# A change to a kernel

A Trainium2 kernel in raw Bass. Each change is traced through the code before it is run; then its result is given, and at the end why.

## The inputs

From the reference program:

~~~python
kernel_name = 'mk_flamingo_gated_d1_seqx_r8_ec5a22'
~~~

The reference program's inputs, by name, type and shape:

~~~text
x: float32 [8, 128, 512]
ctx_4096: float32 [8, 128, 512]
pos_BxS2: int32 [8, 128]
mask_BxSxS2_ik0: int32 [8, 128, 128]
g_xattn: float32 [1]
g_ffn: float32 [1]
L0_xattn_Wq: float32 [512, 4096]
L0_xattn_Wk: float32 [512, 1024]
L0_xattn_Wv: float32 [512, 1024]
L0_xattn_Wo: float32 [4096, 512]
L0_ffn_gate_w: float32 [513, 3]
L0_ffn_gate_b: float32 [3]
L0_ffn_w1: float32 [3, 512, 512]
L0_ffn_b1: float32 [3, 512]
L0_ffn_w2: float32 [3, 512, 512]
L0_ffn_b2: float32 [3, 512]
~~~

## The kernel

This version passes the check below. Parts that the changes do not touch are left out, as marked.

~~~python
from contextlib import ExitStack
import concourse.bass as bass
from concourse import mybir
ALU = mybir.AluOpType
ACT = mybir.ActivationFunctionType
AX = mybir.AxisListType
F32 = mybir.dt.float32
F32R = mybir.dt.float32r
I32 = mybir.dt.int32
P = 128
B = 8
E = 512
EC = E // P
H, KVH, D = 32, 8, 128
# ... lines 15 to 18 left out
NX = 3
# ... lines 20 to 23 left out
UNITS = KVH * B
# ... lines 25 to 29 left out
LAG_S, LAG_P, LAG_Y = 5, 6, 7
# ... lines 31 to 42 left out
W_PER = 2 * EC
W_B = 4 * EC
W_C = W_B + KVH * W_PER
Q_AT = 18
W_A = W_B + EC
AHEAD = 2
W_DVE = 2 * EC
EXPERT_ORDER = ((0, 0), (0, 1), (0, 2), (1, 0), (1, 1), (1, 2))
W_D = W_A + KVH * W_PER
W_END = W_C + len(EXPERT_ORDER) * EC
EXPERT_BLOCK = (0, 1, 4, 2, 3, 5)
NDENSE = 2
DENSE = [(b, e) for e in range(NX) for b in range(NDENSE)]
ITEMS = ([(slot, b) for slot in range(2) for b in range(NDENSE)] +
         [(1, b) for b in range(NDENSE, B)] + [(0, b) for b in range(NDENSE, B)])
CHOSEN = 2 * NDENSE
SLOT_EXPERTS = ((0, 1), (2, 1))
def build(nc, x, ctx_in, pos, mask, g_xattn, g_ffn, Wq, Wk, Wv, Wo, gate_w, gate_b, w1, b1, w2, b2,
          rope_rows, k_scratch, v_scratch, out):
    with ExitStack() as stack:
# ... lines 63 to 73 left out
        xacc = sb("xacc", [P, B, E])
# ... lines 75 to 97 left out
        gwm = sb("gwm", [P, 2, NX])
        b1c = sb("b1c", [P, NX, EC])
        absum = sb("absum", [P, B])
        coef = sb("coef", [P, B, NX])
        pick_row = sb("pick_row", [P, 4, B], I32)
# ... lines 103 to 155 left out
        f1, f2, f_acc, f_bias = sem("f1"), sem("f2"), sem("f_acc"), sem("f_bias")
# ... lines 157 to 172 left out
        def both(j):
            slot, b = ITEMS[j]
            if j < CHOSEN:
                return [dense_at[e][b] for e in SLOT_EXPERTS[slot]]
# ... lines 177 to 180 left out
        b1row = [rope4[:, e, :] for e in range(NX)]
        b2row = [rows[:, e, :] for e in range(NX)]
        unread = rope4[:, NX, :]
        (text, vision, ratio, exp_sum0, logit_max0, exp_inv0, weight1, weight2, spare, pair_inv, top
         ) = [scores[:, n * B:(n + 1) * B] for n in range(11)]
        part = scores[:, 11 * B:14 * B].rearrange("p (b e) -> p b e", e=NX)
        ge = scores[:, 14 * B:17 * B].rearrange("p (b e) -> p b e", e=NX)
        logit_sum, logit, exps, score = [scores[:, n * B:(n + 2 * NX) * B].rearrange("p (t b e) -> p t b e", t=2, e=NX)
# ... lines 189 to 201 left out
        assert len(w_chunks) == W_B
# ... lines 203 to 216 left out
        def project(pe, bank_, stationary, moving, ready=None):
            for c in range(EC):
                if ready is not None:
                    ready(c)
# ... lines 221 to 224 left out
        def project_tile(pe, bank_, weights, h, source, half, ready=None):
            for c in range(EC):
                if ready is not None:
                    ready(c)
# ... lines 229 to 254 left out
        def stored_all(slot, until):
            return 16 * [slot_a(m)[0] for m in range(until)].count(slot)
        def staging(slot):
            if slot < 3:
                return split[:, slot, :, :]
            return kv[:, 2 * (slot - 3):2 * (slot - 2), :, :].rearrange("p n k d -> p n (k d)")
# ... lines 261 to 274 left out
        def store(sp, m):
            keys, half, k, n = tile_a(m)
            slot, _ = slot_a(m)
# ... lines 278 to 282 left out
            sp.dma_start(dst, staging(slot).bitcast(F32)).then_inc(stored[slot], 16)
        def load_kv(sp, slot, g, b):
            sp.dma_start(kv[:, slot, 0:2, :].bitcast(F32), k_scratch[g, b // BH, :, :, b % BH * P:(b % BH + 1) * P]
                         ).then_inc(kv_in[slot], 16)
            sp.dma_start(kv[:, slot, 2:4, :].bitcast(F32), v_scratch[b, :, :, bass.ds(g * P, P)]
                         ).then_inc(kv_in[slot], 16)
# ... lines 289 to 298 left out
        def _(sp):
# ... lines 300 to 317 left out
            for m in range(-AHEAD, TILES_A):
# ... lines 319 to 324 left out
                if m < B:
                    sp.dma_start(xacc[:, m, :], x[m]).then_inc(x_in[m], 16)
                if m == B:
# ... lines 328 to 330 left out
                    sp.dma_start(gwm[:, 0, :], bcast(gate_w[E, :], NX)).then_inc(small_in, 16)
                    sp.dma_start(gwm[:, 1, :], bcast(gate_b, NX)).then_inc(small_in, 16)
                    sp.wait_ge(pool_const, 1)
                    sp.dma_start(gw[:, :, 0:NX], gate_w[0:E, :].rearrange("(c p) e -> p c e", p=P),
                                 allow_slow_non_contiguous=True).then_inc(small_in, 16)
                    for e in range(NX):
# ... lines 337 to 371 left out
            for n in range(W_D, W_END):
                w_load(n, expert_chunk(n)).then_inc(w_in[n % NW], 16)
                if n - W_D < LAG_KV:
                    b = n - W_D
# ... lines 376 to 378 left out
                if n == W_D + 1:
                    sp.wait_ge(q_rot, UNITS)
                    for e in range(NX):
# ... lines 382 to 384 left out
            for e in range(NX):
                sp.dma_start(b2row[e], bcast(b2[e], E)).then_inc(b2_in, 16)
            for b in range(B):
                sp.wait_ge(f_acc, ITEMS.index((b < NDENSE, b)) + 1)
                sp.wait_ge(f_acc, ITEMS.index((0, b)) + 1)
                sp.wait_ge(f_bias, (b + 1) * NX)
                sp.dma_start(out[b], xacc[:, b, :]).then_inc(out_done, 16)
            sp.wait_ge(out_done, 16 * B)
        @block.tensor
        def _(pe):
            def transpose4(bank_, src, done):
                for c in range(4):
                    mm = pe.transpose(bank_[:, c * P:(c + 1) * P], src(c), ident[:, :])
                mm.then_inc(done, 1)
# ... lines 399 to 442 left out
            for m in range(BH, TILES_A):
                keys, half, k, n = tile_a(m)
                if keys:
# ... lines 446 to 454 left out
                    project_tile(pe, qbank[n % 2], wa[half], k % HG, [c[k // HG] for c in cT], 0,
                                 ready=(lambda c: pe.wait_ge(w_lo, EC + c + 1)) if n == 0 else None).then_inc(k_proj, 1)
# ... lines 457 to 467 left out
            def unit(g, par, b, past):
# ... lines 469 to 480 left out
                if has(LAG_P) and past != LAG_P:
                    transpose_probabilities(i - LAG_P, past)
# ... lines 483 to 493 left out
                if past == LAG_P:
                    transpose_probabilities(i - LAG_P, past)
                if past in VALUES_IN:
                    value_tile(2 * B - len(VALUES_IN) + VALUES_IN.index(past))
                if past == LAG_Y:
                    pe.wait_ge(v_lo, 2 * B - 1)
                if has(LAG_Y):
                    p3, b3 = lagged(par, b, LAG_Y)
                    pe.wait_ge(o_lo, i - LAG_Y + 1)
                    if b3 == 0:
                        pe.wait_ge(w_lo, g * W_PER + (W_B + W_PER))
                    if not (isinstance(g, int) and i - LAG_Y < 2):
                        pe.wait_ge(y_acc, i - LAG_Y - 1 + (b == 0))
                    output_product(p3, b3)
                if past == LAG_Y:
                    pe.wait_ge(v_lo, 2 * B)
                if has(LAG_P):
                    _, bs = lagged(par, b, LAG_P)
                    pe.wait_ge(p_lo, i - LAG_P + 1)
                    if past >= LAG_P + 1:
                        pe.wait_ge(o_lo, i - LAG_P)
# ... lines 515 to 523 left out
            def transpose_probabilities(u, past):
                pe.wait_ge(p_norm, u + 1)
                if past >= LAG_P + 1:
# ... lines 527 to 536 left out
            def drain_unit(b):
                if b < LAG_S:
                    u = UNITS + b - LAG_S
                    pe.wait_ge(q_lo, q_lo_count(u, b, KVH))
                    pe.wait_ge(kv_in[u % NKV], (u // NKV + 1) * 32)
                    pe.wait_ge(s_sum, u)
                    score_products(u % B)
                if b < LAG_P:
                    transpose_probabilities(UNITS + b - LAG_P, B)
                u = UNITS + b - LAG_Y
# ... lines 547 to 554 stand in the diff
                    pe.wait_ge(o_lo, u)
                    weighted_values(u % B)
            def h_transpose(hb):
                pe.wait_ge(h_row, hb + 1)
                if hb == 0:
                    pe.wait_ge(q_rot, UNITS)
                elif hb == 2:
                    pe.wait_ge(s_sum, UNITS)
                elif hb >= 4:
                    pe.wait_ge(h_lo, hb - 1)
                transpose4(h_bank(hb), lambda c: rows[:, hb % NROW, c * P:(c + 1) * P], h_t)
# ... lines 566 to 578 left out
            def dense(l, ready=None):
                b, e = DENSE[l]
                if b == 0:
                    pe.wait_ge(w_lo, W_C + (e + 1) * EC)
                if l < 2:
                    pe.wait_ge(h_lo, l + 1)
                else:
                    pe.wait_ge(d_z, l - 1)
# ... lines 587 to 594 stand in the diff
                    pe.wait_ge(w_lo, W_END)
                pe.wait_ge(pair_lo, j + 1)
                if j < 2:
# ... lines 598 to 604 stand in the diff
            def pair_first(j):
                slot, b = ITEMS[j]
                if j == CHOSEN:
                    pe.wait_ge(picks_ok, 1)
                    pe.wait_ge(h_lo, B)
                n = pe.value_load(pick_row[0:1, slot, b:b + 1], min_val=0, max_val=4)
                if j < CHOSEN + 2:
                    pe.wait_ge(d_z, len(DENSE) - 1 + j - CHOSEN)
                else:
                    pe.wait_ge(f_z, 2 * (j - CHOSEN - 1))
# ... lines 615 to 629 left out
            def router():
                pe.wait_ge(fold_ok, 1)
                pe.wait_ge(gate_in, 2)
                pe.wait_ge(tok0_in, 1)
                for b in range(B):
                    pe.matmul(sbank[:, 4 * b:4 * b + 4], gate_rows[b // BH][:, b % BH * P:(b % BH + 1) * P],
                              fold[:, :], start=True, stop=True)
                pe.wait_ge(tok0_in, 2)
# ... lines 638 to 679 stand in the diff
                act.wait_ge(w_in[k], (n // NW + 1) * 16)
                act.activation(dst, wraw[:, k, :], ACT.Copy).then_inc(w_hi, 1)
            def norm_row(which, b):
                if which == 0:
                    act.wait_ge(ln_nmr, 1)
                    if b < NROW:
                        act.wait_ge(c_lo, PIECES - NROW + b + 1)
                    else:
                        act.wait_ge(row_t, b - NROW + 1)
                else:
                    act.wait_ge(h_nmr, b + 1)
                    if b >= NROW:
                        act.wait_ge(h_t, b - NROW + 1)
                    else:
                        act.wait_ge(row_t, B)
                act.activation(rows[:, b % NROW, :], xacc[:, b, :], ACT.Identity, bias=nmr[:, which, b:b + 1],
                               scale=rstd[:, which, b:b + 1]).then_inc((ln_row, h_row)[which], 1)
# ... lines 697 to 703 left out
            def tile_hi(m):
                keys, half, k, n = tile_a(m)
                slot, before = slot_a(m)
                if before:
                    act.wait_ge(stored[slot], 16 * before)
                if keys:
                    act.wait_ge(k_roped, n + 1)
                    act.activation(staging(slot)[:, 0, :], roped_k(n)[:, :], ACT.Copy).then_inc(u_hi, 1)
                else:
                    act.wait_ge(v_proj, n + 1)
                    act.activation(staging(slot)[:, 0, :], value_bank(n)[:, :], ACT.Copy).then_inc(u_hi, 1)
# ... lines 715 to 730 left out
            for m in range(TILES_A):
                keys, _, _, n = tile_a(m)
                if m >= X_AT:
                    row_hi_(m - X_AT)
                    if m - X_AT + 2 < B:
                        norm_row(0, m - X_AT + 2)
# ... lines 737 to 746 left out
                if m == X_AT - 1:
                    norm_row(0, 0)
                    norm_row(0, 1)
# ... lines 750 to 759 left out
            def unit(g, par, b, past):
# ... lines 761 to 763 left out
                if past == LAG_P:
# ... lines 765 to 768 left out
                if has(LAG_Y):
                    act.wait_ge(o_done, i - LAG_Y + 1)
                    if not (isinstance(g, int) and i - LAG_Y < 1):
                        act.wait_ge(y_done, i - LAG_Y)
# ... lines 773 to 789 left out
                if has(LAG_P):
                    act.wait_ge(p_t, i - LAG_P + 1)
                    if past >= LAG_P + 1:
                        act.wait_ge(o_done, i - LAG_P)
                    act.activation(split[:, 1, 0, :], pbank[:, :], ACT.Copy).then_inc(p_hi, 1)
                if has(LAG_S):
                    exponentials(i - LAG_S, (b - LAG_S) % 2, past)
            def exponentials(u, turn, past):
                act.wait_ge(s_max, u + 1)
                if past >= LAG_S + 1:
                    act.wait_ge(p_norm, u)
                for h in range(HG):
                    a = act.activation(prob[:, 0, h * P:(h + 1) * P], scores[:, h * P:(h + 1) * P], ACT.Exp,
                                       bias=nmax[:, turn, h:h + 1], accum_out=psums[:, turn, h:h + 1])
                a.then_inc(s_exp, 1)
            def output_hi(u):
                act.wait_ge(o_done, u + 1)
                act.wait_ge(y_done, u)
                act.activation(split[:, 2, 0, :], obank[:, :], ACT.Copy).then_inc(o_hi, 1)
            def probability_hi(u):
                act.wait_ge(p_t, u + 1)
                act.wait_ge(o_done, u)
# ... lines 812 to 818 stand in the diff
                    act.activation(q_split(0, 1, HG - 1), roped[:, :], ACT.Copy).then_inc(q_hi, 1)
                if b < LAG_P:
                    probability_hi(UNITS + b - LAG_P)
            def s_done_before(t, bq):
                return t - bq % BH - BH + (bq == B - 1)
            def w_expert_hi(n):
                if n == W_C + EC:
                    act.wait_ge(q_proj, UNITS)
                if n == W_C + 2 * EC:
                    act.wait_ge(s_done, UNITS - BH)
                if n == W_C + 3 * EC:
                    act.wait_ge(y_done, UNITS - B)
                if n == W_C + 4 * EC:
                    act.wait_ge(y_done, UNITS)
                if n == W_C + 5 * EC:
                    act.wait_ge(s_done, UNITS)
                buf, k = expert_target(n)
                w_split_hi(n, n % NW, buf[0][:, k, :])
            def gate_copy(hf):
                act.wait_ge(gate_mm, hf + 1)
                act.activation(gate_rows[hf], gate_bank[hf], ACT.Copy).then_inc(gate_in, 1)
            def sum_abs(hb):
                if hb >= 1:
                    act.wait_ge(h_abs, hb)
                act.wait_ge(h_row, hb + 1)
                act.activation(unread, rows[:, hb % NROW, :], ACT.Abs, accum_out=absum[:, hb:hb + 1]
                               ).then_inc(h_abs, 1)
            def h_hi_(hb):
                act.wait_ge(h_t, hb + 1)
                act.activation(xT[0][:, hb, :, :].rearrange("p c t -> p (c t)"), h_bank(hb)[:, :], ACT.Copy
                               ).then_inc(h_hi, 1)
            def dense_act(l):
                b, e = DENSE[l]
                act.wait_ge(d_z, l + 1)
                act.activation(dense_at[e][b], dense_at[e][b], (ACT.Tanh, ACT.Gelu, ACT.Silu)[e]).then_inc(d_fn, 1)
            def pair_act(j):
                for n, which in enumerate(turn_of(j)):
                    e = SLOT_EXPERTS[ITEMS[j][0]][which]
                    act.wait_ge(f_z, 2 * (j - CHOSEN) + n + 1)
                    act.activation(both(j)[which], both(j)[which], (ACT.Tanh, ACT.Gelu, ACT.Silu)[e]).then_inc(f_fn, 1)
            def pair_hi_(j):
                act.wait_ge(f_t, j + 1)
                if j >= 2:
                    act.wait_ge(f2, j - 1)
                else:
                    act.wait_ge(y_done, UNITS)
                act.activation(pair_at(j)[:, 0, :], tbank[:, :], ACT.Copy).then_inc(pair_hi, 1)
            groups(act, unit)
            drain_unit(0)
# ... lines 868 to 930 stand in the diff
                pair_hi_(j - 1)
                pair_act(j)
            pair_hi_(2 * B - 1)
        @block.gpsimd
        def _(pool):
            pool.memset(xT[0][:, 0, :, :].bitcast(F32), 0.0).then_inc(blank_ok, 1)
# ... lines 937 to 959 left out
            def w_expert_lo(n):
                w_split_lo(n, *expert_target(n))
# ... lines 962 to 968 left out
            for m in range(TILES_A):
                keys, half, k, n = tile_a(m)
                if keys:
# ... lines 972 to 974 left out
                    pool.tensor_tensor(roped_k(n)[:, :], turned(n)[:, 0, :], turned(n)[:, 1, :], ALU.add
# ... lines 976 to 985 left out
            def unit(g, par, b, past):
# ... lines 987 to 994 left out
                if has(1):
                    _, bq = lagged(par, b, 1)
                    if past > FILL:
                        pool.wait_ge(q_rot, i)
                        pool.wait_ge(q_lo, i - 1)
                        pool.tensor_tensor(roped[:, :], rot[:, 0, :], rot[:, 1, :], ALU.add).then_inc(q_roped, 1)
# ... lines 1001 to 1008 left out
            def normalise(u, turn, past):
# ... lines 1010 to 1012 left out
                pool.tensor_tensor(heads(prob[:, 1, :]), heads(prob[:, 0, :]),
                                   prec[:, turn, :].unsqueeze(2).to_broadcast([P, HG, P]), ALU.mult
                                   ).then_inc(p_norm, 1)
            def h_pow(hb):
                pool.wait_ge(h_var, hb + 1)
                pool.tensor_tensor(rstd[:, 1, hb:hb + 1], rstd[:, 1, hb:hb + 1], mhalf[:, 0:1], ALU.pow
                                   ).then_inc(h_rstd, 1)
            groups(pool, unit)
            pool.wait_ge(q_rot, UNITS)
            pool.wait_ge(q_lo, UNITS - 1)
            pool.tensor_tensor(roped[:, :], rot[:, 0, :], rot[:, 1, :], ALU.add).then_inc(q_roped, 1)
            pool.wait_ge(q_hi, UNITS)
# ... lines 1025 to 1055 stand in the diff
            def subtract_hi(dst, src, hi, done):
                dve.tensor_tensor(dst, src, hi.bitcast(F32), ALU.subtract).then_inc(done, 1)
            def row_lo_(t):
                dve.wait_ge(row_hi, t + 1)
                subtract_hi(xT[1][:, t, :, :].rearrange("p c t -> p (c t)"), trans[t % 2][:, :],
                            xT[0][:, t, :, :].rearrange("p c t -> p (c t)"), row_lo)
            def c_lo_(k):
# ... lines 1063 to 1069 left out
            def rotate(to, bank_, half, done, between=None):
                def table(k, a, z):
                    return rope[a:z, k, half * BH:(half + 1) * BH, :].rearrange("p b t -> p (b t)")
                dve.tensor_tensor(to[:, 0, :], bank_[:, :], table(0, 0, D), ALU.mult)
                dve.tensor_tensor(to[0:HALF, 1, :], bank_[HALF:D, :], table(1, HALF, D), ALU.mult)
                if between is not None:
                    between()
                dve.tensor_tensor(to[HALF:D, 1, :], bank_[0:HALF, :], table(1, 0, HALF), ALU.mult
                                  ).then_inc(done, 1)
# ... lines 1079 to 1082 left out
            dve.tensor_scalar(posf[:, 1, :], posf[:, 0, :], 0.0, float(MAX_POS), ALU.is_lt, ALU.mult
                              ).then_inc(pos_step, 1)
            dve.wait_ge(pos_step, 2)
            dve.tensor_tensor(posf[:, 2, :], posf[:, 0, :], posf[:, 1, :], ALU.add).then_inc(pos_step, 1)
# ... lines 1087 to 1102 left out
            for m in range(TILES_A):
# ... lines 1104 to 1118 left out
                if m in LN_AT:
                    for t in (2 * LN_AT.index(m), 2 * LN_AT.index(m) + 1):
                        dve.wait_ge(x_in[t], 16)
                        dve.bn_stats(bn[:, 0, t, :], xacc[:, t, :]).then_inc(ln_step, 1)
                        dve.wait_ge(ln_step, 2 * t + 1)
                        dve.bn_aggr(mv[:, 0, t, :], bn[:, 0, t, :]).then_inc(ln_step, 1)
                if m == LN_AT[-1]:
                    dve.wait_ge(ln_step, 2 * B)
                    dve.tensor_scalar(rstd[:, 0, :], mv[:, 0, :, 1], LN_EPS, None, ALU.add).then_inc(ln_var, 1)
                if m == X_AT - 2:
                    dve.wait_ge(ln_rstd, 1)
                    dve.scalar_tensor_tensor(out=nmr[:, 0, :], in0=mv[:, 0, :, 0], scalar=-1.0,
                                             in1=rstd[:, 0, :], op0=ALU.mult, op1=ALU.mult).then_inc(ln_nmr, 1)
                    dve.wait_ge(mask_in, 16)
                    dve.tensor_scalar(limit[:, :, :], limit[:, :, :].bitcast(I32), 0.0, MASKED, ALU.is_equal,
                                      ALU.mult).then_inc(limit_ok, 1)
                if m >= X_AT:
                    row_lo_(m - X_AT)
                if m == 3 * B + 1:
# ... lines 1138 to 1140 left out
                    dve.tensor_tensor(fold[:, :], ident[0:8, 0:4], ident[0:8, 4:8], ALU.add).then_inc(fold_ok, 1)
# ... lines 1142 to 1144 left out
            def unit(g, par, b, past):
# ... lines 1146 to 1148 left out
                if has(1):
# ... lines 1150 to 1157 left out
                    if past <= FILL:
# ... lines 1159 to 1161 left out
                        dve.tensor_tensor(roped[:, :], rot[:, 0, :], rot[:, 1, :], ALU.add).then_inc(q_roped, 1)
                if has(LAG_Y):
                    output_lo(i - LAG_Y)
# ... lines 1165 to 1168 left out
                if has(LAG_P):
                    probability_lo(i - LAG_P)
                if is_last(g, b) and b == B - 1:
                    dve.wait_ge(q_proj, UNITS)
                    dve.wait_ge(q_roped, UNITS - 1)
                    rotate(rot, qbank[b % 2], b // BH, q_rot, between=lambda: reciprocals(i - LAG_S, (b - LAG_S) % 2))
                else:
                    if has(LAG_S):
                        reciprocals(i - LAG_S, (b - LAG_S) % 2)
                    if has(LAG_Y):
                        add_output(i - LAG_Y, (b - LAG_Y) % B)
            def output_lo(u):
                dve.wait_ge(o_hi, u + 1)
                subtract_hi(split[:, 2, 1, :], obank[:, :], split[:, 2, 0, :], o_lo)
            def probability_lo(u):
                dve.wait_ge(p_hi, u + 1)
                subtract_hi(split[:, 1, 1, :], pbank[:, :], split[:, 1, 0, :], p_lo)
            def mask_and_max(u, bs):
                dve.wait_ge(s_done, u + 1)
                dve.tensor_tensor(heads(scores[:, :]), score_parts[:, :, 1, :],
                                  limit[:, bs, :].unsqueeze(1).to_broadcast([P, HG, P]), ALU.add
                                  ).then_inc(s_part, 1)
                dve.wait_ge(s_part, u + 1)
                dve.tensor_tensor(heads(scores[:, :]), score_parts[:, :, 0, :], heads(scores[:, :]),
                                  ALU.add).then_inc(s_sum, 1)
# ... lines 1194 to 1196 left out
            def reciprocals(u, turn):
                dve.wait_ge(s_exp, u + 1)
                dve.reciprocal(prec[:, turn, :], psums[:, turn, :]).then_inc(s_rec, 1)
            def add_output(u, b3):
                dve.wait_ge(y_done, u + 1)
                dve.scalar_tensor_tensor(out=xacc[:, b3, :], in0=ybank[b3 % 2][:, :], scalar=gates[:, 0:1],
                                         in1=xacc[:, b3, :], op0=ALU.mult, op1=ALU.add).then_inc(y_acc, 1)
            def h_lo_(hb):
                dve.wait_ge(h_hi, hb + 1)
                subtract_hi(xT[1][:, hb, :, :].rearrange("p c t -> p (c t)"), h_bank(hb)[:, :],
                            xT[0][:, hb, :, :].rearrange("p c t -> p (c t)"), h_lo)
            def h_stats(hb):
                dve.wait_ge(y_acc, UNITS - B + hb + 1)
                dve.bn_stats(bn[:, 1, hb, :], xacc[:, hb, :]).then_inc(h_step, 1)
                dve.wait_ge(h_step, 2 * hb + 1)
                dve.bn_aggr(mv[:, 1, hb, :], bn[:, 1, hb, :]).then_inc(h_step, 1)
                dve.wait_ge(h_step, 2 * hb + 2)
                dve.tensor_scalar(rstd[:, 1, hb:hb + 1], mv[:, 1, hb, 1:2], LN_EPS, None, ALU.add
                                  ).then_inc(h_var, 1)
            def h_neg_mean(hb):
                dve.wait_ge(h_rstd, hb + 1)
                dve.scalar_tensor_tensor(out=nmr[:, 1, hb:hb + 1], in0=mv[:, 1, hb, 0:1], scalar=-1.0,
                                         in1=rstd[:, 1, hb:hb + 1], op0=ALU.mult, op1=ALU.mult).then_inc(h_nmr, 1)
            def dense_z(l):
                b, e = DENSE[l]
                dve.wait_ge(d_proj, l + 1)
                if l == 0:
                    dve.wait_ge(b1_in, 16 * NX)
                    dve.wait_ge(q_roped, UNITS)
                if e == 1:
                    dve.wait_ge(s_part, UNITS)
                if e == 2:
                    dve.wait_ge(p_t, UNITS)
# ... lines 1230 to 1291 stand in the diff
            def then(ins):
                ins.then_inc(route_step, 1)
                steps[0] += 1
            def settle():
                dve.wait_ge(route_step, steps[0])
            def tt(o, a, b_, op):
                then(dve.tensor_tensor(o, a, b_, op))
# ... lines 1299 to 1301 left out
            def over_e(ap, n):
                return ap.unsqueeze(2).to_broadcast([P, n, NX])
            def over_b(ap, n):
                return ap.unsqueeze(1).to_broadcast([P, n, NX])
# ... lines 1306 to 1310 left out
            ts(text, sbank[:, 64:64 + B], 1.0 / ((P - VISION) * E), None, ALU.mult)
            ts(vision, sbank[:, 64 + B:64 + 2 * B], 1.0 / (VISION * E), 1e-8, ALU.mult, ALU.add)
# ... lines 1313 to 1315 left out
            tt(ratio, ratio, text, ALU.mult)
            settle()
            tt(part, over_e(ratio, B), over_b(gwm[:, 0, :], B), ALU.mult)
            settle()
            for t in range(2):
                tt(logit_sum[:, t, :, :], part, over_b(gwm[:, 1, :], B), ALU.add)
            settle()
            for hf in range(2):
                dve.wait_ge(gate_in, hf + 1)
                dve.tensor_tensor(tok0[:, hf * BH:(hf + 1) * BH, :],
                                  gate_rows[hf].rearrange("p (b t) -> p b t", t=P)[:, :, 0:1].to_broadcast([8, BH, 4]),
                                  fold[:, :].unsqueeze(1).to_broadcast([8, BH, 4]), ALU.mult).then_inc(tok0_in, 1)
            dve.wait_ge(route_mm, 1)
            tt(flat(logit), flat(logit_sum),
               sbank[:, 0:8 * B].rearrange("p (b e) -> p b e", e=4)[:, :, 0:NX], ALU.add)
# ... lines 1331 to 1336 left out
            then(dve.tensor_reduce(flat2(exp_sum), flat(exps), AX.X, ALU.add))
# ... lines 1338 to 1340 left out
            tt(flat(score), flat(exps), over_e(flat2(exp_inv), 2 * B), ALU.mult)
# ... lines 1342 to 1345 left out
            tt(out_of[:, 1, :], ge[:, :, 1], ge[:, :, 2], ALU.mult)
            tt(in_it[:, 0, :], ge[:, :, 0], ge[:, :, 2], ALU.max)
            settle()
            ts(in_it[:, 1, :], out_of[:, 1, :], -1.0, 1.0, ALU.mult, ALU.add)
            ts(out_of[:, 0, :], in_it[:, 0, :], -1.0, 1.0, ALU.mult, ALU.add)
            ts(pick_row[:, 1, :], out_of[:, 1, :], -3.0, 4.0, ALU.mult, ALU.add)
            ts(pick_row[:, 3, :], out_of[:, 1, :], -2.0, 5.0, ALU.mult, ALU.add)
            settle()
            then(dve.tensor_copy(pick_row[:, 0, :], out_of[:, 0, :]))
            ts(pick_row[:, 2, :], out_of[:, 0, :], 2.0, None, ALU.add)
# ... lines 1356 to 1358 left out
            def pair_add(j):
                for n, which in enumerate(turn_of(j)):
                    if n == 0:
                        dve.wait_ge(f1, j - CHOSEN + 1)
                        if j >= CHOSEN + 2:
                            dve.wait_ge(f_t, j - 1)
                        else:
                            dve.wait_ge(h_abs, B)
                            dve.wait_ge(route_mm, 1)
                            dve.wait_ge(f_t, j - CHOSEN)
                    dve.tensor_tensor(both(j)[which], qbank[j % 2][:, :], b1row[SLOT_EXPERTS[ITEMS[j][0]][which]], ALU.add
                                      ).then_inc(f_z, 1)
            def pair_select(j):
                slot, b = ITEMS[j]
                if j < CHOSEN:
                    dve.wait_ge(d_fn, DENSE.index((b, (1, 2)[slot])) + 1)
                else:
                    dve.wait_ge(f_fn, 2 * (j - CHOSEN) + 2)
                dve.copy_predicated(both(j)[0], masks[:, slot, b:b + 1].to_broadcast([P, 512]), both(j)[1]
                                    ).then_inc(f_sel, 1)
# ... lines 1379 to 1381 left out
            def ranked_weights():
                own = score[:, 0, :, :]
                tt(top, own[:, :, 0], own[:, :, 1], ALU.max)
                tt(spare, own[:, :, 0], own[:, :, 1], ALU.min)
                settle()
                tt(weight1, top, own[:, :, 2], ALU.max)
                tt(pair_inv, top, own[:, :, 2], ALU.min)
                settle()
                tt(weight2, spare, pair_inv, ALU.max)
                settle()
                tt(top, weight1, weight2, ALU.add)
                tt(spare, ge[:, :, 0], ge[:, :, 2], ALU.mult)
                tt(pair_inv, out_of[:, 0, :], ge[:, :, 1], ALU.mult)
                settle()
                ts(top, top, 1e-8, None, ALU.add)
                tt(spare, spare, pair_inv, ALU.add)
                settle()
                then(dve.reciprocal(pair_inv, top))
                ts(text, spare, -1.0, 1.0, ALU.mult, ALU.add)
                settle()
            def slot_weights():
                ts(pair_inv, pair_inv, gates[:, 1:2], None, ALU.mult)
                settle()
                tt(weight1, weight1, pair_inv, ALU.mult)
                tt(weight2, weight2, pair_inv, ALU.mult)
                settle()
                tt(parts[:, 0, :], weight1, spare, ALU.mult)
                tt(parts[:, 1, :], weight2, spare, ALU.mult)
                tt(parts[:, 2, :], weight2, text, ALU.mult)
                tt(parts[:, 3, :], weight1, text, ALU.mult)
                settle()
                tt(weight[:, :, :], parts[:, 0:2, :], parts[:, 2:4, :], ALU.add)
                settle()
                tt(parts[:, 0:2, :], weight[:, :, :], out_of[:, :, :], ALU.mult)
                tt(coef[:, :, 0], weight[:, 0, :], in_it[:, 0, :], ALU.mult)
                tt(coef[:, :, 2], weight[:, 1, :], in_it[:, 1, :], ALU.mult)
                settle()
                dve.tensor_tensor(coef[:, :, 1], parts[:, 0, :], parts[:, 1, :], ALU.add).then_inc(coef_ok, 1)
# ... lines 1420 to 1434 stand in the diff
                    dve.wait_ge(f_acc, b + 1)
                if slot == 0 and b >= NDENSE:
                    dve.wait_ge(f_bias, (b + 1) * NX)
                dve.wait_ge(f2, j + 1)
# ... lines 1439 to 1472 stand in the diff
_INS = ["x", "ctx_4096", "pos_BxS2", "mask_BxSxS2_ik0", "g_xattn", "g_ffn", "L0_xattn_Wq", "L0_xattn_Wk",
        "L0_xattn_Wv", "L0_xattn_Wo", "L0_ffn_gate_w", "L0_ffn_gate_b", "L0_ffn_w1", "L0_ffn_b1",
        "L0_ffn_w2", "L0_ffn_b2"]
def kernel(**inputs):
    import numpy as np
    import concourse.bacc as bacc
    from concourse.bass_utils import run_bass_kernel_spmd as run
# ... lines 1480 to 1503 left out
~~~

## The check

Each version is built for the chip and then run in the instruction-level simulator with its race detector on. The run must end, and the outputs must be finite and agree with the reference within bounds. A version can fail by a data race, a semaphore race, a deadlock, NaN or inf, wrong values, a read of memory that it has not written, or a refusal by the build. The simulator fills memory that was never written with NaN and refuses most reads of bytes that still belong to an earlier tile.

## Change 1, to the kernel above

~~~diff
--- before.py
+++ after.py
@@ -547,8 +547,8 @@
                 pe.wait_ge(o_lo, u + 1)
                 pe.wait_ge(y_acc, u - 1)
                 output_product(1, u % B)
-                if 2 <= b < LAG_P:
-                    h_transpose(b - 2)
+                if 3 <= b < LAG_P:
+                    h_transpose(b - 3)
                 if b < LAG_P:
                     u = UNITS + b - LAG_P
                     pe.wait_ge(p_lo, u + 1)
@@ -587,8 +587,10 @@
                 project(pe, qbank[l % 2], lambda a, c: xT[a][:, b, c, :], lambda a, c: w1_at[e][a][:, c, :],
                         ready=ready).then_inc(d_proj, 1)
             second_bank = [ybank[0], ybank[1], pbank, obank]
-            def second_tile(j):
+            def second_pick(j):
                 slot, b = ITEMS[j]
+                return pe.value_load(pick_row[0:1, 2 + slot, b:b + 1], min_val=2, max_val=5)
+            def second_tile(j, n):
                 if j == 0:
                     pe.wait_ge(w_lo, W_C + 5 * EC)
                 if j == NDENSE:
@@ -598,7 +600,6 @@
                     pe.wait_ge(y_acc, UNITS - 1 + j)
                 elif j >= 4:
                     pe.wait_ge(f_acc, j - 3)
-                n = pe.value_load(pick_row[0:1, 2 + slot, b:b + 1], min_val=2, max_val=5)
                 project(pe, second_bank[j % 4], lambda a, c: pair_at(j)[:, a, c * P:(c + 1) * P],
                         lambda a, c: big[:, bass.ds(n, 1), a, c * 512:(c + 1) * 512].rearrange(
                             "p n k -> p (n k)")).then_inc(f2, 1)
@@ -638,42 +639,48 @@
                 pe.matmul(sbank[:, 4 * B:8 * B], sel[0:8, 1, :], tok0.rearrange("p b e -> p (b e)"),
                           start=True, stop=True).then_inc(route_mm, 1)
             groups(pe, unit)
-            for b in range(4):
+            for b in range(5):
                 drain_unit(b)
             dense(0)
-            drain_unit(4)
+            drain_unit(5)
+            h_transpose(3)
             dense(1)
-            drain_unit(5)
+            drain_unit(6)
             h_transpose(4)
+            h_transpose(5)
             dense(2)
-            drain_unit(6)
-            h_transpose(5)
-            dense(3)
             h_transpose(6)
             h_transpose(7)
             gate_products(0)
             ratio_sums()
             gate_products(1)
-            dense(4, ready=lambda c: router() if c == 1 else None)
+            dense(3, ready=lambda c: router() if c == 1 else None)
+            dense(4)
             dense(5)
             pair_first(4)
             pair_transpose(0)
+            n = second_pick(0)
             pair_first(5)
             pair_transpose(1)
-            second_tile(0)
+            second_tile(0, n)
+            n = second_pick(1)
             pair_transpose(2)
-            second_tile(1)
+            second_tile(1, n)
+            n = second_pick(2)
             pair_transpose(3)
-            second_tile(2)
+            second_tile(2, n)
+            n = second_pick(3)
             pair_transpose(4)
-            second_tile(3)
+            second_tile(3, n)
             for j in range(CHOSEN + 2, 2 * B):
+                n = second_pick(j - 2)
                 pair_first(j)
                 pair_transpose(j - 1)
-                second_tile(j - 2)
+                second_tile(j - 2, n)
+            n = second_pick(2 * B - 2)
             pair_transpose(2 * B - 1)
-            second_tile(2 * B - 2)
-            second_tile(2 * B - 1)
+            second_tile(2 * B - 2, n)
+            second_tile(2 * B - 1, second_pick(2 * B - 1))
         @block.scalar
         def _(act):
             def w_split_hi(n, k, dst):
@@ -812,7 +819,8 @@
                 act.activation(split[:, 1, 0, :], pbank[:, :], ACT.Copy).then_inc(p_hi, 1)
             def drain_unit(b):
                 output_hi(UNITS + b - LAG_Y)
-                w_expert_hi(W_D + (0, 1, 2, 3, 5, 7, 9)[b])
+                if b < LAG_Y - 1:
+                    w_expert_hi(W_D + (0, 1, 2, 3, 5, 7)[b])
                 if b == 0:
                     act.wait_ge(q_roped, UNITS)
                     act.wait_ge(s_done, s_done_before(UNITS - 1, B - 1))
@@ -868,63 +876,65 @@
             exponentials(UNITS - 5, 1, B)
             drain_unit(1)
             exponentials(UNITS - 4, 0, B)
-            norm_row(1, 0)
             drain_unit(2)
             exponentials(UNITS - 3, 1, B)
-            norm_row(1, 1)
-            h_hi_(0)
+            norm_row(1, 0)
             sum_abs(0)
             drain_unit(3)
             exponentials(UNITS - 2, 0, B)
+            norm_row(1, 1)
+            h_hi_(0)
+            w_expert_hi(W_D + 4)
+            sum_abs(1)
+            drain_unit(4)
+            exponentials(UNITS - 1, 1, B)
+            norm_row(1, 2)
             h_hi_(1)
-            sum_abs(1)
-            w_expert_hi(W_D + 4)
-            drain_unit(4)
-            norm_row(1, 2)
+            w_expert_hi(W_D + 6)
             norm_row(1, 3)
-            exponentials(UNITS - 1, 1, B)
+            sum_abs(2)
             dense_act(0)
-            h_hi_(2)
-            sum_abs(2)
-            w_expert_hi(W_D + 6)
             drain_unit(5)
             norm_row(1, 4)
+            w_expert_hi(W_D + 8)
+            sum_abs(3)
+            h_hi_(2)
+            drain_unit(6)
             h_hi_(3)
-            w_expert_hi(W_D + 8)
             norm_row(1, 5)
-            sum_abs(3)
+            norm_row(1, 6)
+            w_expert_hi(W_D + 9)
+            sum_abs(4)
+            sum_abs(5)
             dense_act(1)
-            drain_unit(6)
+            w_expert_hi(W_D + 10)
             h_hi_(4)
-            norm_row(1, 6)
-            w_expert_hi(W_D + 10)
-            for b in range(4, 7):
-                sum_abs(b)
-            w_expert_hi(W_D + 11)
             h_hi_(5)
             norm_row(1, 7)
+            sum_abs(6)
             h_hi_(6)
             h_hi_(7)
             sum_abs(7)
             gate_copy(0)
+            w_expert_hi(W_D + 11)
+            gate_copy(1)
             w_expert_hi(W_D + 12)
-            gate_copy(1)
             act.wait_ge(score_exp_in, 1)
             act.activation(exps, logit, ACT.Exp).then_inc(score_exp, 1)
             dense_act(2)
             dense_act(3)
-            for k in range(13, 16):
+            for k in range(13, 17):
                 w_expert_hi(W_D + k)
-            pair_hi_(0)
             dense_act(4)
             dense_act(5)
+            w_expert_hi(W_D + 17)
+            pair_hi_(0)
+            w_expert_hi(W_D + 18)
+            pair_act(4)
+            w_expert_hi(W_D + 19)
             pair_hi_(1)
-            w_expert_hi(W_D + 16)
-            pair_act(4)
-            for k in range(17, 20):
-                w_expert_hi(W_D + k)
+            pair_act(5)
             pair_hi_(2)
-            pair_act(5)
             pair_hi_(3)
             pair_hi_(4)
             for j in range(CHOSEN + 2, 2 * B):
@@ -1025,31 +1035,30 @@
             pool.tensor_tensor(q_split(1, 1, HG - 1), roped[:, :], q_split(0, 1, HG - 1).bitcast(F32),
                                ALU.subtract).then_inc(q_lo, 1)
             normalise(UNITS - 5, 1, B)
-            h_pow(0)
             w_expert_lo(W_D)
             w_expert_lo(W_D + 1)
             normalise(UNITS - 4, 0, B)
-            h_pow(1)
+            h_pow(0)
             w_expert_lo(W_D + 2)
             normalise(UNITS - 3, 1, B)
+            h_pow(1)
             w_expert_lo(W_D + 3)
             normalise(UNITS - 2, 0, B)
             h_pow(2)
-            h_pow(3)
             w_expert_lo(W_D + 4)
             w_expert_lo(W_D + 5)
             normalise(UNITS - 1, 1, B)
+            h_pow(3)
             h_pow(4)
             w_expert_lo(W_D + 6)
             w_expert_lo(W_D + 7)
             h_pow(5)
             w_expert_lo(W_D + 8)
+            h_pow(6)
             w_expert_lo(W_D + 9)
-            h_pow(6)
             w_expert_lo(W_D + 10)
-            w_expert_lo(W_D + 11)
             h_pow(7)
-            for n in range(W_D + 12, W_END):
+            for n in range(W_D + 11, W_END):
                 w_expert_lo(n)
         @block.vector
         def _(dve):
@@ -1230,62 +1239,61 @@
                 dve.tensor_tensor(dense_at[e][b], qbank[l % 2][:, :], b1row[e], ALU.add).then_inc(d_z, 1)
             groups(dve, unit)
             output_lo(UNITS - 7)
-            add_output(UNITS - B, 0)
             mask_and_max(UNITS - 5, 3)
             probability_lo(UNITS - 6)
+            add_output(UNITS - B, 0)
             reciprocals(UNITS - 5, 1)
             add_output(UNITS - 7, 1)
-            h_stats(0)
             output_lo(UNITS - 6)
             mask_and_max(UNITS - 4, 4)
-            h_neg_mean(0)
             probability_lo(UNITS - 5)
+            h_stats(0)
             reciprocals(UNITS - 4, 0)
             add_output(UNITS - 6, 2)
-            h_stats(1)
             output_lo(UNITS - 5)
             mask_and_max(UNITS - 3, 5)
-            h_neg_mean(1)
             probability_lo(UNITS - 4)
+            h_neg_mean(0)
+            h_stats(1)
             reciprocals(UNITS - 3, 1)
             add_output(UNITS - 5, 3)
             output_lo(UNITS - 4)
-            h_lo_(0)
             mask_and_max(UNITS - 2, 6)
             probability_lo(UNITS - 3)
+            h_neg_mean(1)
             h_stats(2)
             reciprocals(UNITS - 2, 0)
-            h_stats(3)
             add_output(UNITS - 4, 4)
-            h_neg_mean(2)
-            h_neg_mean(3)
             output_lo(UNITS - 3)
-            h_lo_(1)
+            h_lo_(0)
             mask_and_max(UNITS - 1, 7)
             probability_lo(UNITS - 2)
+            h_neg_mean(2)
+            h_stats(3)
+            reciprocals(UNITS - 1, 1)
+            h_stats(4)
+            add_output(UNITS - 3, 5)
+            h_neg_mean(3)
+            output_lo(UNITS - 2)
+            h_lo_(1)
+            probability_lo(UNITS - 1)
+            h_neg_mean(4)
             dense_z(0)
-            h_stats(4)
-            reciprocals(UNITS - 1, 1)
-            add_output(UNITS - 3, 5)
-            h_neg_mean(4)
-            output_lo(UNITS - 2)
-            h_lo_(2)
-            probability_lo(UNITS - 1)
-            dense_z(1)
             h_stats(5)
             add_output(UNITS - 2, 6)
             h_neg_mean(5)
+            h_stats(6)
+            output_lo(UNITS - 1)
+            h_lo_(2)
+            h_neg_mean(6)
             h_lo_(3)
-            output_lo(UNITS - 1)
-            h_stats(6)
-            dense_z(2)
-            h_lo_(4)
-            h_neg_mean(6)
+            dense_z(1)
             add_output(UNITS - 1, 7)
             h_stats(7)
+            h_lo_(4)
+            h_neg_mean(7)
             h_lo_(5)
-            h_neg_mean(7)
-            dense_z(3)
+            dense_z(2)
             h_lo_(6)
             h_lo_(7)
             steps = [0]
@@ -1420,15 +1428,16 @@
                 dve.wait_ge(coef_ok, 1)
             def added(b):
                 return ITEMS.index((1, b)) + 1
-            def bias(b):
-                if b == 0:
+            def bias(n):
+                b, e = n // NX, n % NX
+                if n == 0:
                     dve.wait_ge(b2_in, 16 * NX)
-                dve.wait_ge(f_acc, added(b))
-                for e in range(NX):
-                    if e >= 1:
-                        dve.wait_ge(f_bias, b * NX + e)
-                    dve.scalar_tensor_tensor(out=xacc[:, b, :], in0=b2row[e], scalar=coef[:, b, e:e + 1],
-                                             in1=xacc[:, b, :], op0=ALU.mult, op1=ALU.add).then_inc(f_bias, 1)
+                if e == 0:
+                    dve.wait_ge(f_acc, added(b))
+                else:
+                    dve.wait_ge(f_bias, n)
+                dve.scalar_tensor_tensor(out=xacc[:, b, :], in0=b2row[e], scalar=coef[:, b, e:e + 1],
+                                         in1=xacc[:, b, :], op0=ALU.mult, op1=ALU.add).then_inc(f_bias, 1)
             def add_slot(j):
                 slot, b = ITEMS[j]
                 if slot == 1 and b < NDENSE:
@@ -1439,34 +1448,40 @@
                 dve.scalar_tensor_tensor(out=xacc[:, b, :], in0=(ybank[0], ybank[1], pbank, obank)[j % 4][:, :],
                                          scalar=weight[:, slot, b:b + 1], in1=xacc[:, b, :], op0=ALU.mult, op1=ALU.add
                                          ).then_inc(f_acc, 1)
+            dense_z(3)
+            pair_select(0)
             dense_z(4)
-            pair_select(0)
+            pair_select(1)
+            ranked_weights()
             dense_z(5)
-            pair_select(1)
+            slot_weights()
+            pair_select(2)
+            pair_select(3)
             pair_add(4)
             pair_lo_(0)
-            ranked_weights()
-            pair_select(2)
-            pair_select(3)
+            pair_add(5)
             pair_lo_(1)
-            slot_weights()
+            pair_select(4)
+            add_slot(0)
             pair_lo_(2)
-            pair_add(5)
-            add_slot(0)
-            pair_select(4)
+            pair_select(5)
+            add_slot(1)
             pair_lo_(3)
-            add_slot(1)
-            pair_select(5)
             add_slot(2)
             pair_lo_(4)
             add_slot(3)
+            done = 0
             for j in range(CHOSEN + 2, 2 * B):
                 pair_add(j)
                 pair_lo_(j - 1)
+                bias(done)
+                bias(done + 1)
                 pair_select(j)
                 add_slot(j - 2)
-                if j - CHOSEN - 2 < B:
-                    bias(j - CHOSEN - 2)
+                if B <= j - 2 < B + 4:
+                    bias(done + 2)
+                done += 3 if B <= j - 2 < B + 4 else 2
+            assert done == B * NX
             pair_lo_(2 * B - 1)
             add_slot(2 * B - 2)
             add_slot(2 * B - 1)
~~~

### Trace

1. Hunks in diff order, without judgement.
 - PE `drain_unit`: `h_transpose(b - 2)` for b of 2..5 becomes `h_transpose(b - 3)` for b of 3..5. It touches `rows`, `h_bank` and `h_t`.
 - PE `second_tile`: the `value_load` of `pick_row` moves into `second_pick`, and its result is passed as `n`.
 - PE tail: the order of drains, dense tiles and transposes changes. `router` moves from `dense(4)` into `dense(3)`, and picks are loaded earlier.
 - ACT `drain_unit`: the weight chunk is skipped for b = 6.
 - ACT tail: the order of `norm_row`, `sum_abs`, `h_hi_`, `w_expert_hi`, `dense_act` and `pair_hi_` changes.
 - Pool tail: `h_pow` moves against `w_expert_lo` and `normalise`.
 - DVE drain: the order of `add_output`, `h_stats`, `h_neg_mean`, `h_lo_` and `dense_z` changes. `dense_z(3)` moves past routing.
 - DVE `bias(n)` now does one (row, expert) step per call.
 - DVE tail: new order of selects, weights and adds, with a running `done`.

2. `second_pick(0)`: does the load read `pick_row` before it is written? It follows `pair_first(4)`, which executes `pe.wait_ge(picks_ok, 1)` because j == CHOSEN = 4. PE issues this load later on the same queue, so the wait covers it. The last call, `second_pick(2 * B - 1)`, uses ITEMS[15] = (0, 7), a column inside `[P, 4, B]`. Bounds 2..5 are unchanged. Closed.

3. Weight chunk order on ACT. The drains give 0, 1, 2, 3 for b = 0..3. Then come 4, 5 (b = 4), 6, 7 (b = 5), 8, 9, 10, 11, 12, 13..16, 17, 18, 19. The tuple has six entries and the guard is `b < LAG_Y - 1` = 6, so no index runs off. Pool runs 0..10 and then `range(W_D + 11, W_END)`, also in order. The two sequences agree.

4. `bias` and `done`. In `range(6, 16)`, j - 2 runs 4..13. The condition `B <= j - 2 < B + 4` holds for four trips (j = 10..13), so the total is 4·3 + 6·2 = 24 = B·NX, and the assert holds.
 - First trip, j = 6: `bias(0)` wants f_acc ≥ added(0) = 3, and four adds are done.
 - Middle trip, j = 12: done is 17 after the trip. `bias(15)` is row 5 and wants f_acc 8, with 10 present. `add_slot(10)` is (0, 2) and wants f_bias 9, with 16 issued.
 - Last trip, j = 15: `bias(23)` completes. `add_slot(15)` is (0, 7) and wants 24, which is reached.
 Each step with e ≥ 1 waits `f_bias` n, so its row's earlier write is complete. The Trainium skill warns that a same-engine read after write on VectorE needs a semaphore, and these waits supply it. Closed.

5. `rows` slots under `norm_row(1, ·)`. New order: norm 0, sum 0, norm 1, sum 1, norm 2, norm 3, sum 2, norm 4, sum 3, norm 5, norm 6, sum 4, sum 5, norm 7, sum 6, sum 7. NROW's definition is left out. For NROW = 4, norm 4 follows sum 0 and norm 7 follows sum 3. For NROW = 3, norm 3 follows sum 0 and norm 7 follows sum 4. The h_abs waits inside later `sum_abs` calls show those reads complete, and `h_t` covers PE. Nothing is found for either value.

6. `scores` reuse in the drain. `mask_and_max(U-4)` (U = UNITS = 64) follows `reciprocals(U-5)`, which waits s_exp. The same pairing holds for U-3, U-2 and U-1. Routing follows `reciprocals(U-1)`. Closed.

7. Early drain, looking for a cycle.
 - DVE `h_neg_mean(0)` needs Pool `h_pow(0)`, placed after `normalise(U-4)`. That needs `reciprocals(U-4)`, which DVE issues earlier, and `h_stats(0)`, earlier still. The chain moves.
 - PE `drain_unit(3)` runs `h_transpose(0)`, needing h_row 1. ACT issues `norm_row(1, 0)` before its `drain_unit(3)`, and `h_neg_mean(0)` precedes it on DVE.
 - PE `drain_unit(4)` runs `h_transpose(1)`, needing h_row 2. ACT's `norm_row(1, 1)` precedes its `drain_unit(4)`, and `h_neg_mean(1)` needs only `h_pow(1)`, after `normalise(U-3)`.
 Through ACT `exponentials(U-1, 1, B)` the four queues advance.

8. Next segment on ACT. After `exponentials(UNITS - 1, 1, B)` the new order is `norm_row(1, 2)`, `h_hi_(1)`, `w_expert_hi(W_D + 6)`, `norm_row(1, 3)`, `sum_abs(2)`, `dense_act(0)`, `drain_unit(5)`. `norm_row(1, 3)` needs h_nmr 4, that is `h_neg_mean(3)`, which DVE issues after `add_output(UNITS - 3, 5)`. That add needs y_done U-2, given by PE's `drain_unit(4)`. So ACT can reach `dense_act(0)`, which executes `act.wait_ge(d_z, l + 1)` with l = 0: d_z ≥ 1.

9. Who gives d_z 1? Only `dense_z(0)`, the first `d_z` increment on DVE. The new DVE order there is `h_neg_mean(3)`, `output_lo(UNITS - 2)`, `h_lo_(1)`, `probability_lo(UNITS - 1)`, `h_neg_mean(4)`, `dense_z(0)`. Does anything before `dense_z(0)` need ACT beyond `dense_act(0)`? `output_lo(u)` begins `dve.wait_ge(o_hi, u + 1)`, so u = 62 wants o_hi ≥ 63.

10. Who gives the 63rd o_hi? ACT's `output_hi`, one increment per unit. In `drain_unit(b)` the call is `output_hi(UNITS + b - LAG_Y)` with LAG_Y = 7: b = 4 gives unit 61 and o_hi 62; b = 5 gives unit 62 and o_hi 63. The unit loop lags by 7 and ends at unit 56. So the 63rd comes from `drain_unit(5)`, queued behind `dense_act(0)`.

11. The loop closes: ACT holds at d_z ≥ 1; DVE holds at o_hi ≥ 63, ahead of the `dense_z(0)` that would give d_z. The Trainium skill on PSUM states that the ScalarE and VectorE queues are strict FIFO, so neither passes its wait. Before the change `dense_z(0)` stood ahead of `output_lo(UNITS - 2)`, which kept this same ACT order live. Could `probability_lo(UNITS - 1)` or another engine break it? PE and Pool increment neither o_hi nor d_z in the printed code.

12. Remaining places, briefly. `dense(3)` with `router` needs tok0 from DVE routing, which now precedes `dense_z(3)`; `dense(3)` wants only d_z 2, so this is consistent. `pair_select(1)` wants d_fn 4, given by `dense_act(3)` after `dense_z(3)`; also consistent. Lines of `gate_products` are left out.

13. Weighing: the ACT/DVE cycle on d_z and o_hi depends on fixed queue order and holds on every schedule, before any later tail code executes. No earlier race appeared in the drain. Expected: the run stalls with ACT at `dense_act(0)` and DVE at `output_lo(UNITS - 2)`.

Verdict before the run: it deadlocks (chance of passing: 3 in 100).

### Result

The version deadlocked.

~~~text
DeadlockException: Deadlock detected!
simulate(): machine quiescent with 22 timeline(s) still parked — deadlock:
  core 0 I-2909: parked on SemWait { wait: SyncWait { sync_type: semaphore, id: 176, ant_name: Some("o_lo"), wait_mode: sem_ge_imm, wait_value: Some(63), wait_reg: None }, receive_overhead_ns: 12 }
  core 0 I-6019: parked on SemWait { wait: SyncWait { sync_type: semaphore, id: 201, ant_name: Some("d_z"), wait_mode: sem_ge_imm, wait_value: Some(1), wait_reg: None }, receive_overhead_ns: 8 }
  core 0 I-673: parked on SemWait { wait: SyncWait { sync_type: semaphore, id: 122, ant_name: Some("w_lo"), wait_mode: sem_ge_imm, wait_value: Some(92), wait_reg: None }, receive_overhead_ns: 0 }
  core 0 I-6776: parked on SemWait { wait: SyncWait { sync_type: semaphore, id: 121, ant_name: Some("w_hi"), wait_mode: sem_ge_imm, wait_value: Some(92), wait_reg: None }, receive_overhead_ns: 35 }
[cut]
~~~

## Trying a fix

Step 11 found this cycle. The message's d_z ≥ 1 is ACT at `dense_act(0)`; o_lo ≥ 63 is PE in `drain_unit(5)`, starved by DVE's `output_lo(UNITS - 2)`. The moved `dense_z(0)` must precede that call again; the o_hi line is likely in the cut part.

~~~diff
--- before.py
+++ after.py
@@ -1275,9 +1275,9 @@
             add_output(UNITS - 3, 5)
             h_neg_mean(3)
+            dense_z(0)
             output_lo(UNITS - 2)
             h_lo_(1)
             probability_lo(UNITS - 1)
             h_neg_mean(4)
-            dense_z(0)
             h_stats(5)
             add_output(UNITS - 2, 6)
~~~

PE reaches `dense(0)` after `drain_unit(4)` and needs only h_lo 1 and w_lo 84, both supplied earlier, so d_z 1 comes and ACT can give o_hi 63. The later printed waits on d_z 2, h_nmr, h_t and f_acc trace through without a cycle. The risk is a fault that the stall hid: routing now precedes `dense_z(3)`, and the placement of its buffers and banks is left out. Chance of passing: 80 in 100.

The patched version passed the check.

The pass confirms the cycle and that `dense_z(0)` ahead of `output_lo(UNITS - 2)` cures it; no chip run was made. It gives up this deferral in part and orders that call behind `dense(0)`. "must precede that call again" is false: by the printed waits, moving `dense_act(0)` behind `drain_unit(5)` on ACT would open the cycle too. "so d_z 1 comes" also needs q_roped 64 and b1_in 48; the loads that raise b1_in are left out.

## Why change 1 failed

The rule that decides the case is in the Trainium skill on PSUM: the ScalarE and VectorE queues are strict FIFO, so neither engine passes its parked wait. In the first kernel `dense_z(0)` stood ahead of `output_lo(UNITS - 2)`, which protected the same ACT order. A chip would hang too (not run).

The trace in hindsight. The verdict before the run was right, and steps 8 to 11 decided it.

Step 5 is false in one case: "the h_abs waits inside later `sum_abs` calls show those reads complete". With NROW = 3, `norm_row(1, 6)` reuses the slot that `sum_abs(3)` reads, and the wait for h_abs 4 sits in `sum_abs(4)`, issued after it. With NROW = 4 the claim holds. NROW is left out, so the printed code does not tell which case applies. The first kernel also issues `norm_row(1, 6)` between `sum_abs(3)` and `sum_abs(4)`, and both it and the patched version pass.

Step 12 left `gate_products` open, and the deadlock settles nothing about it. The patched version runs through that part and passes, which shows no fault there in the simulator.

To carry over. When instructions are reordered on an in-order engine, take each wait that moved or whose increment moved, pair it with the instruction that increments its semaphore, and check that nothing queued ahead of that increment waits, directly or through another engine, for work queued behind the wait.
